# A change to a kernel

A Trainium2 kernel in raw Bass. Each change is traced through the code before it is run; then its result is given, and at the end why.

## The inputs

The reference program's inputs, by name, type and shape:

~~~text
L0_attn_x: float32 [2, 1024, 128]
L0_attn_Wq: float32 [128, 128]
L0_attn_bq: float32 [128]
L0_attn_Wk: float32 [128, 1024]
L0_attn_bk: float32 [1024]
L0_attn_Wv: float32 [128, 1024]
L0_attn_bv: float32 [1024]
L0_attn_Wo: float32 [1024, 128]
L0_attn_bo: float32 [128]
L0_attn_Wc: float32 [8, 64]
L0_ffn_group_centroids: float32 [8, 128]
L0_ffn_expert_centroids: float32 [32, 128]
L0_ffn_bias: float32 [32]
L0_ffn_wg: float32 [32, 128, 256]
L0_ffn_wu: float32 [32, 128, 256]
L0_ffn_wd: float32 [32, 256, 128]
L0_ffn_sg: float32 [128, 256]
L0_ffn_su: float32 [128, 256]
L0_ffn_sd: float32 [256, 128]
~~~

## The kernel

This version passes the check below. Parts that the changes do not touch are left out, as marked.

~~~python
from contextlib import ExitStack
import concourse.bass as bass
from concourse import mybir
F32 = mybir.dt.float32
F32R = mybir.dt.float32r
BF16 = mybir.dt.bfloat16
U32 = mybir.dt.uint32
I32 = mybir.dt.int32
ALU = mybir.AluOpType
ACT = mybir.ActivationFunctionType
AX = mybir.AxisListType
P = 128
B, T, D = 2, 1024, 128
NT = B * T // P
HT = T // P
E, G, K = 32, 8, 4
EG = E // G
KG = G // 2
HID = 256
HC = HID // P
CAP = int(B * T / E * K * 1.25)
PAIR = 2 * CAP
PT = PAIR // P
NPAIR = E // 2
SLOTS = E * CAP
SKIP = 2 * SLOTS
DX = D + 8
X_TOK, X_EXP = D, D + 1
RES = K * B * T
LAYER = 2 * RES
NH, LAT, HD = 16, 64, 8
HG = 4
NG = NH // HG
RW = 32
R0 = 2
VW = LAT + 1
SCALE = 1.0 / 8.0
NEG = -1.0e30
C_ID, C_TRI, C_CS, C_CT, C_I8, C_I32 = 0, 128, 256, 384, 512, 520
C_SQ, C_LQ, C_SK, C_LK, C_S2, C_L2, C_EPS, C_ONE = 552, 553, 554, 555, 556, 557, 558, 560
C_TOK, C_EID, C_K, C_N = 688, 704, 709, 713
ROWS = [(i, c, min(512, (i + 1) * P) if c == 0 else (i - 3) * P) for i in range(HT) for c in range(1 + i // 4)]
NS = 2 * len(ROWS)
CHUNKS = [(j, j * P, 512 - j * P, 0) for j in range(4)] + \
         [(j, max(512, j * P), 1024 - max(512, j * P), 1) for j in range(8)]
NC = len(CHUNKS)
SLOT = HG * NC
AT_QK, AT_SPLIT, AT_LN, AT_TR, AT_SC, AT_READ, AT_CNT, AT_S0 = 0, 2, 3, 10, 14, 16, 16, 18
AT_MAX, AT_MT, AT_QC = AT_S0 + NS, AT_S0 + NS + 2, AT_S0 + NS + 3
G_COMB, G_LN1, G_LN0, G_ROUTE = 0, 1, NG, NG + 1
def score_bank(f):
    return 2 if f == 2 else 6
def program(nc, x, Wq, bq, WkT, bk, Wv, bv, Wo, bo, WcT, gcen, ecen, ebias, wg, wu, wd, sg, su, sd, consts, out):
    xbuf = nc.dram_tensor("xbuf", [SLOTS, DX], F32).ap()
    ybuf = nc.dram_tensor("ybuf", [RES, D], F32).ap()
    x_t = x.rearrange("b (n p) d -> p (b n) d", p=P)
    out_t = out.rearrange("b (n p) d -> p (b n) d", p=P)
    with ExitStack() as ctx:
        def sb(name, shape, dt=F32):
            return ctx.enter_context(nc.sbuf_tensor(name, shape, dt))
        def sem(name):
            return ctx.enter_context(nc.semaphore(name))
        PS = ctx.enter_context(nc.psum_tensor("PS", [P, 8, 512], F32))
        def flat(b0, n):
            return PS[:, b0:b0 + n, :].rearrange("p b n -> p (b n)")
# ... lines 66 to 71 left out
        xs = sb("xs", [P, NT, D])
# ... lines 73 to 104 left out
        gate = sb("gate", [P, 2, HT * K])
# ... lines 106 to 113 left out
        yg = sb("yg", [P, HT, K, D])
# ... lines 115 to 137 left out
        M = sb("M", [P, HT, HG, RW])
# ... lines 139 to 141 left out
        area_v = sb("area_v", [P, HT * NH * VW + P - VW])
        def parts(area, first, *shapes):
            views, at = [], first
            for shape, pattern, sizes in shapes:
                v = area[:, at:at + shape]
                views.append(v.rearrange(pattern, **sizes) if pattern else v)
                at += shape
            assert at <= area.shape[1]
            return views
# ... lines 151 to 166 left out
        wgt, wut, wdt, xe = [wgt0, wgt1], [wut0, wut1], [wdt0, wdt1], [xe0, xe1]
        oh, pc, geq = parts(yg[:].rearrange("p t k d -> p (t k d)"), 0, *[(HT * K * E, "p (n e) -> p n e", dict(e=E))] * 2,
                            (HT * KG * G, "p (n e) -> p n e", dict(e=G)))
        yT = parts(area_v, 0, (T, None, None), (T, None, None))
        s_const = sem("s_const")
        s_x = sem("s_x")
        s_cen = sem("s_cen")
        s_w = sem("s_w")
        s_zero = sem("s_zero")
        s_fill = sem("s_fill")
        s_filly = sem("s_filly")
        s_cst = sem("s_cst")
        s_dve = sem("s_dve")
        s_act = sem("s_act")
        s_cn = sem("s_cn")
# ... lines 182 to 189 left out
        xnT_ps = sem("xnT_ps")
        xnT_ready = sem("xnT_ready")
        nrm_ready = sem("nrm_ready")
        sc_ready = sem("sc_ready")
# ... lines 194 to 197 left out
        cum_ready = sem("cum_ready")
        slot_ready = sem("slot_ready")
        scat = sem("scat")
        sh_gu = sem("sh_gu")
# ... lines 202 to 216 left out
        y_out = [sem(f"y_out{j}") for j in range(2)]
        gath = [sem(f"gath{t}") for t in range(HT)]
        comb = sem("comb")
        v_ps = sem("v_ps")
        v_a = sem("v_a")
# ... lines 222 to 243 left out
        N_W = 13 * 16
        @block.sync
        def _(sp):
            sp.dma_start(cst[:], consts).then_inc(s_const, 16)
            for h in range(4):
                sp.dma_start(xs[:, 4 * h:4 * h + 4, :], x_t[:, 4 * h:4 * h + 4, :]).then_inc(s_x, 16)
            sp.dma_start(cen[0:G, :], gcen).then_inc(s_cen, 16)
            sp.dma_start(cen[G:G + E, :], ecen).then_inc(s_cen, 16)
# ... lines 252 to 256 left out
            for k in range(4):
                sp.dma_start(xb_flat[:, k * zrow:(k + 1) * zrow], zt[:, 0:zrow]).then_inc(s_fill, 16)
            sp.dma_start(sgw[:], sg).then_inc(s_w, 16)
            sp.dma_start(suw[:], su).then_inc(s_w, 16)
            sp.dma_start(sdw[:], sd.rearrange("(c p) d -> p c d", p=P)).then_inc(s_w, 16)
            sp.dma_start(wkT, WkT).then_inc(s_w, 16)
            sp.dma_start(wq_in[:].rearrange("p h d -> p (h d)"), Wq).then_inc(s_w, 16)
            sp.dma_start(wv_in[:], Wv).then_inc(s_w, 16)
            sp.dma_start(wo_in[:], Wo.rearrange("(c p) d -> p c d", p=P)).then_inc(s_w, 16)
            for a in range(2):
                sp.dma_start(wcT[a * LAT:(a + 1) * LAT, a, :], WcT).then_inc(s_w, 16)
            sp.dma_start(bq2[:].rearrange("a h d -> a (h d)"), bq).then_inc(s_w, 16)
            sp.dma_start(bk2[:], bk).then_inc(s_w, 16)
            sp.dma_start(bvc[:], bv).then_inc(s_w, 16)
            sp.dma_start(bor[:], bo.rearrange("(a n) -> a n", a=1)).then_inc(s_w, 16)
            yb_flat = ybuf.rearrange("(p c) d -> p (c d)", p=P)
            for k in range(2):
                sp.dma_start(yb_flat[:, k * HG * T:(k + 1) * HG * T], zt).then_inc(s_filly, 16)
            def pair_in(L, n, j):
                if L or not isinstance(n, int) or n >= 2:
                    sp.wait_ge(y_sb, n * 2 + 2 * NPAIR * L)
                sp.dma_start(wgt[j], wg[bass.ds(n * 2, 2)].rearrange("e p h -> p e h")).then_inc(w_in[j], 16)
                sp.dma_start(wut[j], wu[bass.ds(n * 2, 2)].rearrange("e p h -> p e h")).then_inc(w_in[j], 16)
                for a in range(2):
                    sp.dma_start(wdt[j][:, a], wd[bass.ds(n * 2 + a, 1)].rearrange("e (c p) d -> p (e c) d", p=P))\
                        .then_inc(w_in[j], 16)
                sp.wait_ge(scat, 64 * 16 * (L + 1))
                sp.dma_start(xe[j], xbuf[bass.ds(n * PAIR, PAIR)].rearrange("(c p) d -> p c d", p=P)).then_inc(x_in[j], 16)
            def expert_pairs(L):
                for j in range(2):
                    pair_in(L, j, j)
                with sp.Fori(0, NPAIR // 2 - 1) as it:
                    for j in range(2):
                        pair_in(L, it * 2 + (j + 2), j)
            def results(L, H, t):
                if t == 0:
                    for j in range(2):
                        sp.wait_ge(y_out[j], 16 * PT * NPAIR // 2 * (L + 1))
                if 2 * L + H > 0:
                    sp.wait_ge(comb, (2 * L + H - 1) * HT + t + 1)
                tile = H * HT + t
                sp.dma_start(yg[:, t], ybuf[tile * P * K:(tile + 1) * P * K].rearrange("(p k) d -> p k d", k=K))\
                    .then_inc(gath[t], 16)
            expert_pairs(0)
            for t in range(HT):
# ... lines 302 to 315 left out
            for t in range(NT):
                if t < HT:
                    results(1, 1, t)
                sp.wait_ge(comb, NT + t + 1)
                sp.dma_start(out_t[:, t, :], xs[:, t, :]).then_inc(s_out, 16)
            sp.wait_ge(s_out, 16 * NT)
        @block.gpsimd
        def _(pool):
            for k in range(2):
                nc.gpsimd.memset(Kz[k][:].rearrange("p h t -> p (h t)").bitcast(F32), 0.0).then_inc(s_zero, 1)
            def scatter(L, H, lo, hi):
                pool.wait_ge(slot_ready, 2 * L + H + 1)
                pool.wait_ge(s_fill, 16 * 4)
                for t in range(lo, hi):
                    for k in range(K):
                        pool.indirect_dma_start(
                            xbuf[:, :], bass.IndirectOffsetOnAxis(ap=sidx[:, H, t * K + k:t * K + k + 1], axis=0),
                            xn[:, H * HT + t, :], None, bounds_check=SLOTS - 1, oob_is_err=False).then_inc(scat, 16)
            def results(L):
                pool.wait_ge(s_filly, 32)
                if L:
                    pool.wait_ge(comb, NT)
                with pool.Fori(0, NPAIR // 2) as it:
                    for j in range(2):
                        pool.wait_ge(y_sb, it * 4 + (2 * NPAIR * L + 2 * j + 4))
                        pool.sem_inc(y_begun, 1)
                        for t in range(PT):
                            pool.indirect_dma_start(
                                ybuf[:, :], bass.IndirectOffsetOnAxis(ap=yidx[:, j, t:t + 1], axis=0),
                                yo[j][:, t, :], None, bounds_check=RES - 1, oob_is_err=False).then_inc(y_out[j], 16)
# ... lines 346 to 352 left out
        def _(act):
# ... lines 354 to 357 left out
            nc.scalar.activation(csq[:, 1:2], csq[:, 0:1], ACT.Sqrt).then_inc(s_cn, 1)
            def ln_std_dev(r):
                act.wait_ge(ln_stat, r + 1)
                nc.scalar.activation(std[:], mv[:, :, 1], ACT.Sqrt, bias=cst[:, C_EPS:C_EPS + 1]).then_inc(ln_std, 1)
            def ln_scaled(r, H, norms):
                for q in range(2):
                    act.wait_ge(xnT_ps, 2 * r + q + 1)
                    nc.scalar.activation(xnT[:, H * T + 512 * q:H * T + 512 * q + 512], PS[:, q, :], ACT.Copy)\
                        .then_inc(xnT_ready, 1)
                if norms:
                    for t in range(HT):
                        act.wait_ge(xn_ready, HT * r + t + 1)
                        ins = nc.scalar.activation(sqj[:], xn[:, H * HT + t, 0:D], ACT.Square,
                                                   accum_out=ssq[:, t:t + 1])
                        ins.then_inc(s_act, 1)
                        n_act[0] += 1
                        act.wait_ge(s_act, n_act[0])
                    nc.scalar.activation(nrm[:, H, :], ssq[:], ACT.Sqrt).then_inc(nrm_ready, 1)
            n_act = [1]
            def gates(f):
                act.wait_ge(gd_ready, f + 1)
                nc.scalar.activation(ge[:, f % 2], gd[:, f % 2], ACT.Exp).then_inc(ge_ready, 1)
            def shared(L):
                for q in range(4):
                    for c in range(HC):
                        n = 8 * L + 2 * q + c
                        act.wait_ge(sh_gu, n + 1)
                        if n >= 4:
                            act.wait_ge(sh_h, n - 3)
                        nc.scalar.activation(sil[q % 2][:, c, :], PS[:, 2 + c, :], ACT.Silu).then_inc(sh_sil, 1)
            def experts(L):
                with act.Fori(0, NPAIR // 2) as it:
                    for j in range(2):
                        act.wait_ge(xeT_ps, it * 2 + (NPAIR * L + j + 1))
                        nc.scalar.activation(xeT[j][:], flat(0, 2)[:, 0:PAIR], ACT.Copy).then_inc(xeT_sb, 1)
                        for a in range(2):
                            for c in range(HC):
                                act.wait_ge(gu_ready, it * 8 + (4 * NPAIR * L + 4 * j + 2 * a + c + 1))
                                act.wait_ge(h_ready, it * 8 + (4 * NPAIR * L + 4 * j + 2 * a + c + 1))
                                nc.scalar.activation(sil[a][:, c, 0:CAP], PS[:, 2 + c, 0:CAP], ACT.Silu)\
                                    .then_inc(sil_ready, 1)
            def qk_round(Gi):
                for q, col in ((0, C_SQ), (1, C_SK)):
                    act.wait_ge(qk_ps, 2 * Gi + q + 1)
                    if Gi and q == 0:
                        act.wait_ge(qc_ready, Gi)
                    if Gi and q == 1:
                        act.wait_ge(kz_ready, 16 * HG * Gi)
                    nc.scalar.activation((Qn, Kn)[q][:], flat(2 * q, 2), ACT.Identity,
                                         scale=cst[:, col:col + 1]).then_inc(tq_ready, 1)
            def values(b):
                if b:
                    act.wait_ge(wo_ps, HT)
                for j in range(HT):
                    act.wait_ge(v_ps, HT * b + j + 1)
                    nc.scalar.activation(vs[:, j, 0:8, 0:LAT], PS[:, 2 * (j % 2), :].rearrange("p (h l) -> p h l", l=LAT),
                                         ACT.Copy).then_inc(v_a, 1)
            def heads(Gi):
                for n in range(SLOT):
                    N = SLOT * Gi + n
                    if n == AT_QK + 1 and Gi + 1 < B * NG:
                        qk_round(Gi + 1)
                    if n == AT_TR + 1 and Gi == G_LN1:
                        ln_scaled(3, 1, False)
                    if n == AT_TR + 1 and Gi == G_LN0:
                        ln_scaled(4, 0, True)
                    if n == AT_LN + 1 and Gi in (G_LN1, G_LN0):
                        ln_std_dev({G_LN1: 3, G_LN0: 4}[Gi])
                    if n == AT_S0 and Gi == G_ROUTE:
                        gates(2)
                    w = CHUNKS[n % NC][2]
                    act.wait_ge(st_ready, N + 1)
                    if N >= 4:
                        act.wait_ge(pv_done, N - 3)
                    nc.scalar.activation(pT[:, N % 4, 0:w], PS[:, 4 + N % 2, 0:w], ACT.Exp).then_inc(exp_done, 1)
            def out_rows(b):
                for i in range(HT):
                    n = HT * b + i
                    act.wait_ge(yt_ps, n + 1)
                    if n >= 2:
                        act.wait_ge(wo_ps, n - 1)
                    nc.scalar.activation(yT[i % 2][:, 0:512], PS[:, 2 * (i % 2), :], ACT.Copy).then_inc(yt_a, 1)
            for r, H, norms in ((0, 0, True), (1, 1, True)):
                ln_std_dev(r)
                ln_scaled(r, H, norms)
            gates(0)
            gates(1)
            shared(0)
            experts(0)
            ln_std_dev(2)
            ln_scaled(2, 0, False)
            for b in range(B):
                values(b)
                if b == 0:
                    qk_round(0)
                for g in range(NG):
                    heads(NG * b + g)
                out_rows(b)
            ln_std_dev(5)
            ln_scaled(5, 1, True)
            gates(3)
            shared(1)
            experts(1)
        @block.vector
        def _(dve):
            n_dve = [0]
            def link(ins):
                n_dve[0] += 1
                ins.then_inc(s_dve, 1)
                dve.wait_ge(s_dve, n_dve[0])
            tt, ts, stt = nc.vector.tensor_tensor, nc.vector.tensor_scalar, nc.vector.scalar_tensor_tensor
            nc.vector.memset(wcT[:], 0.0).then_inc(s_zero, 1)
            nc.vector.memset(M[:], 0.0)
            nc.vector.memset(mxp[:], -3.0e38)
            nc.vector.memset(wqx[:], 0.0)
            nc.vector.memset(wkx[:], 0.0)
            nc.vector.memset(bqf[:], 0.0)
            link(nc.vector.memset(bkf[:], 0.0))
            nc.vector.memset(bkf[:, :, 0:R0], 1.0)
            nc.vector.memset(ones2[:].bitcast(F32), 1.0)
            nc.vector.memset(xn[:, :, D:DX], 0.0)
            nc.vector.memset(st[:], 0.0)
            nc.vector.memset(mv[:], 0.0).then_inc(h_ready, 2)
            nc.vector.memset(rn[:], 0.0).then_inc(y_sb, 2)
            nc.vector.memset(rec[:], 0.0).then_inc(y_ps, 2)
            nc.vector.memset(gsum[:], 0.0)
            nc.vector.memset(mxm[:], 0.0)
            dve.wait_ge(s_const, 16)
            nc.vector.tensor_copy(identb[:], ident)
# ... lines 487 to 493 left out
            link(nc.vector.reciprocal(csq[:, 3:4], csq[:, 2:3]))
            ts(cenn[:], cen[:], csq[:, 3:4], None, ALU.mult).then_inc(s_cnn, 1)
            dve.wait_ge(s_ct, 1)
            nc.vector.tensor_copy(cenT[:], PS[:, 6, 0:G + E]).then_inc(s_ctc, 1)
            def fold():
                dve.wait_ge(s_w, N_W)
                dve.wait_ge(s_wk, 1)
                for r in range(3):
                    c = slice(R0 + HD * r, R0 + HD * r + HD)
                    ts(wqx[:, :, c], wq_in[:], SCALE, None, ALU.mult)
                    ts(bqf[:, :, c], bq2[:], SCALE, None, ALU.mult)
                    nc.vector.tensor_copy(wkx[:, :, c], PS[:, 6, 0:P].rearrange("p (h d) -> p h d", d=HD))
                    link(nc.vector.tensor_copy(bkf[:, :, c], PS[0:2, 7, 0:P].rearrange("p (h d) -> p h d", d=HD)))
                nc.vector.tensor_copy(brow[:], PS[0:1, 7, P:2 * P])
                for src, dst in ((bqf, bqx), (bkf, bkx)):
                    f = src[:].rearrange("p h r -> p (h r)")
                    link(ts(bqs[:].bitcast(F32R), f, cst[0:2, C_S2:C_S2 + 1], None, ALU.mult))
                    link(stt(dst[:], f, cst[0:2, C_L2:C_L2 + 1], bqs[:], ALU.mult, ALU.add))
                nc.vector.memset(rstd[:], 0.0).then_inc(s_ax, 1)
            def ln(r, H):
                t0 = H * HT
                for t in range(HT):
                    ins = nc.vector.bn_stats(st[:, t, :], xs[:, t0 + t, :])
                link(ins)
                for t in range(HT):
                    ins = nc.vector.bn_aggr(mv[:, t, :], st[:, t, :])
                ins.then_inc(ln_stat, 1)
                dve.wait_ge(ln_std, r + 1)
                link(nc.vector.reciprocal(rstd[:], std[:]))
                if r >= 2:
                    dve.wait_ge(scat, 64 * 16)
                for t in range(HT):
                    ts(xn[:, t0 + t, 0:D], xs[:, t0 + t, :], mv[:, t, 0:1], rstd[:, t:t + 1], ALU.subtract, ALU.mult)\
                        .then_inc(xn_ready, 1)
            def route_scores(f, H):
                bank = score_bank(f)
                dve.wait_ge(nrm_ready, f + 1)
                link(ts(rn[:], nrm[:, H, :], 1e-12, None, ALU.max))
                link(nc.vector.reciprocal(rn[:], rn[:]))
                dve.wait_ge(sc_ready, f + 1)
                sc = PS[:, bank, 0:HT * (G + E)].rearrange("p (t n) -> p t n", n=G + E)
                link(tt(gs[:], sc[:, :, 0:G], rn[:].unsqueeze(2).broadcast_to([P, HT, G]), ALU.mult))
                tt(es[:], sc[:, :, G:G + E], rn[:].unsqueeze(2).broadcast_to([P, HT, E]), ALU.mult).then_inc(sc_read, 1)
            def route_choice(f, H):
                dve.wait_ge(sc_read, f + 1)
                link(tt(es[:], es[:], ebb[:].unsqueeze(1).broadcast_to([P, HT, E]), ALU.add))
                for t in range(HT):
                    ins = nc.vector.max(v8[:, t, :], gs[:, t, :])
# ... lines 542 to 546 left out
                link(tt(geq[:], cst[:, C_I8:C_I8 + G].unsqueeze(1).broadcast_to([P, HT * KG, G]),
                        idf[:].rearrange("p t k -> p (t k)").unsqueeze(2).broadcast_to([P, HT * KG, G]), ALU.is_equal))
                link(nc.vector.tensor_reduce(gm[:], geq[:].rearrange("p (t k) g -> p t g k", k=KG), AX.X, ALU.add))
                ts(pen[:], gm[:], 1.0e9, -1.0e9, ALU.mult, ALU.add)
                gmf = gm[:].rearrange("p t g -> p (t g)").unsqueeze(2).broadcast_to([P, HT * G, EG])
                pnf = pen[:].rearrange("p t g -> p (t g)").unsqueeze(2).broadcast_to([P, HT * G, EG])
                mkf = mk[:].rearrange("p t (g e) -> p (t g) e", e=EG)
                link(tt(mkf, es[:].rearrange("p t (g e) -> p (t g) e", e=EG), gmf, ALU.mult))
                link(tt(mkf, mkf, pnf, ALU.add))
                for t in range(HT):
                    ins = nc.vector.max(v8[:, t, :], mk[:, t, :])
# ... lines 558 to 565 left out
                with nc.allow_low_precision("zeros and ones"):
                    nc.vector.tensor_reduce(sel[:, H * HT:H * HT + HT, :], oh[:].rearrange("p (t k) e -> p t e k", k=K),
                                            AX.X, ALU.add).then_inc(sel_ready, 1)
            def route_slots(f, H):
                dve.wait_ge(ge_ready, f + 1)
                link(nc.vector.tensor_reduce(gsum[:], ge[:, H], AX.X, ALU.add))
                link(nc.vector.reciprocal(gsum[:], gsum[:]))
                tt(ge[:, H], ge[:, H], gsum[:].unsqueeze(2).broadcast_to([P, HT, K]), ALU.mult)
                dve.wait_ge(cum_ready, f + 1)
                cnt = PS[:, score_bank(f) + 1, H * HT * E:(H + 1) * HT * E].rearrange("p (t e) -> p t e", e=E)
                link(tt(pc[:].rearrange("p (t k) e -> p t k e", k=K), oh[:].rearrange("p (t k) e -> p t k e", k=K),
                        cnt.unsqueeze(2).broadcast_to([P, HT, K, E]), ALU.mult))
                link(nc.vector.tensor_reduce(pos[:], pc[:], AX.X, ALU.add))
                ts(over[:], pos[:], float(CAP), float(SKIP), ALU.is_gt, ALU.mult)
                ts(keep[:], pos[:], float(CAP), 0.5, ALU.is_le, ALU.mult)
                link(stt(slf[:], eif[:].rearrange("p t k -> p (t k)"), float(CAP), pos[:], ALU.mult, ALU.add))
                nc.vector.tensor_copy(xn[:, H * HT:H * HT + HT, X_EXP:X_EXP + K], eif[:])
                ts(xn[:, H * HT:H * HT + HT, X_TOK], cst[:, C_TOK + H * HT:C_TOK + H * HT + HT],
                   float(LAYER * (f // 2)), None, ALU.add)
                link(tt(gate[:, H, :], ge[:, H].rearrange("p t k -> p (t k)"), keep[:], ALU.mult))
                stt(sidx[:, H, :], slf[:], -1.0, over[:], ALU.add, ALU.add).then_inc(slot_ready, 1)
            def shared(L):
                for q in range(4):
                    for c in range(HC):
                        n = 8 * L + 2 * q + c
                        dve.wait_ge(sh_sil, n + 1)
                        if n >= 4:
                            dve.wait_ge(sh_y, (n - 4) // 2 + 1)
                        tt(hb[q % 2][:, c, :], sil[q % 2][:, c, :], PS[:, 4 + c, :], ALU.mult).then_inc(sh_h, 1)
                    if q:
                        shared_x(L, q - 1)
                shared_x(L, 3)
            def shared_x(L, q):
                dve.wait_ge(sh_y, 4 * L + q + 1)
                xq = xs[:, 4 * q:4 * q + 4, :].rearrange("p t d -> p (t d)")
                stt(xq, PS[:, 6 + q % 2, :], 0.5, xq, ALU.mult, ALU.add).then_inc(sh_x, 1)
            def result_rows(L, it, j):
                def step(i):
                    return it * 8 + (4 * NPAIR * L + 4 * j + i)
                dve.wait_ge(x_in[j], it * 16 + (16 * NPAIR // 2 * L + 16))
                tt(hit[:], xe[j][:, :, X_EXP:X_EXP + K], eid[:].unsqueeze(2).broadcast_to([P, PT, K]), ALU.is_equal)\
                    .then_inc(idx_step, 1)
                dve.wait_ge(idx_step, step(1))
                ts(eid[:], eid[:], 2.0, None, ALU.add)
                tt(hit[:], hit[:], cst[:, C_K:C_K + K].unsqueeze(1).broadcast_to([P, PT, K]), ALU.mult).then_inc(idx_step, 1)
                dve.wait_ge(idx_step, step(2))
                nc.vector.tensor_reduce(kth[:], hit[:], AX.X, ALU.add).then_inc(idx_step, 1)
                dve.wait_ge(idx_step, step(3))
                if L or not isinstance(it, int) or it:
                    dve.wait_ge(y_out[j], it * (16 * PT) + 16 * PT * NPAIR // 2 * L)
                stt(yidx[:, j, :], kth[:], float(LAYER * (L + 1)), xe[j][:, :, X_TOK], ALU.add, ALU.subtract)\
                    .then_inc(idx_step, 1)
                dve.wait_ge(idx_step, step(4))
            def experts(L):
                link(nc.vector.tensor_copy(eid[:], cst[:, C_EID:C_EID + PT]))
                two_pairs(L, 0)
                with dve.Fori(0, NPAIR // 2 - 1) as it:
                    two_pairs(L, it + 1)
            def two_pairs(L, it):
                for j in range(2):
                    for a in range(2):
                        for c in range(HC):
                            dve.wait_ge(sil_ready, it * 8 + (4 * NPAIR * L + 4 * j + 2 * a + c + 1))
                            if c == 0:
                                dve.wait_ge(y_ps, it * 4 + (2 * NPAIR * L + 2 * j + a) + 1)
                            tt(hb[a][:, c, 0:CAP], sil[a][:, c, 0:CAP], PS[:, 4 + c, 0:CAP], ALU.mult)\
                                .then_inc(h_ready, 1)
                    result_rows(L, it, j)
                    for a in range(2):
                        dve.wait_ge(y_ps, it * 4 + (2 * NPAIR * L + 2 * j + a + 3))
                        ya = PS[:, 6 + a, 0:3 * D].rearrange("p (t d) -> p t d", d=D)
                        if a == 0:
                            nc.vector.tensor_copy(yo[j][:, 0:2, :], ya[:, 0:2, :])
                            nc.vector.tensor_copy(yo[j][0:64, 2, :], ya[0:64, 2, :]).then_inc(y_sb, 1)
                        else:
                            nc.vector.tensor_copy(yo[j][64:P, 2, :], ya[64:P, 0, :])
                            nc.vector.tensor_copy(yo[j][:, 3:5, :], ya[:, 1:3, :]).then_inc(y_sb, 1)
            def combine(L, H):
                for t in range(HT):
                    dve.wait_ge(gath[t], 16 * (2 * L + H + 1))
                    xt = xs[:, H * HT + t, :]
                    for k in range(K):
                        ins = stt(xt, yg[:, t, k, :], gate[:, H, t * K + k:t * K + k + 1], xt, ALU.mult, ALU.add)
                        if k < K - 1:
                            link(ins)
                    ins.then_inc(comb, 1)
                dve.wait_ge(comb, HT * (2 * L + H + 1))
            def qk_parts(Gi):
                for q, (dst, col) in enumerate(((Qn, C_LQ), (Kn, C_LK))):
                    dve.wait_ge(tq_ready, 2 * Gi + q + 1)
                    stt(dst[:], flat(2 * q, 2), cst[:, col:col + 1], dst[:].bitcast(F32), ALU.mult, ALU.add)\
                        .then_inc(qk_split, 1)
            def row_max(Gi, s):
                i, c, w = ROWS[s // 2]
                hp = s % 2
                dve.wait_ge(s_ready, NS * Gi + s + 1)
                nc.vector.tensor_reduce(mxp[:, i, c, 2 * hp:2 * hp + 2], PS[:, 2 * hp:2 * hp + 2, 0:w], AX.X, ALU.max)\
                    .then_inc(smax, 1)
            def max_parts(Gi):
                dve.wait_ge(smax, NS * Gi + NS)
                link(tt(mxm[:], mxp[:, :, 0, :], mxp[:, :, 1, :], ALU.max))
                if Gi:
                    dve.wait_ge(mt_ready, Gi)
                link(ts(M[:, :, :, 0].bitcast(F32R), mxm[:], -1.0, None, ALU.mult))
                stt(M[:, :, :, 1].bitcast(F32R), mxm[:], -1.0, M[:, :, :, 0], ALU.mult, ALU.subtract)\
                    .then_inc(m_ready, 1)
            def q_with_max(Gi):
                dve.wait_ge(mt_ready, Gi + 1)
                tt(Qc[Gi % 2][:], flat(0, 2), Qn[:].bitcast(F32), ALU.add).then_inc(qc_ready, 1)
            def normalise(Gi, hh, half):
                X = HG * Gi + hh
                dve.wait_ge(pv_done, SLOT * Gi + NC * hh + (4 if half == 0 else NC))
                o = PS[:, 6 + half, :].rearrange("p (t l) -> p t l", l=P)
                link(nc.vector.reciprocal(rec[:, half], o[:, :, LAT:VW]))
                h = (Gi % NG) * HG + hh
                tt(os_[:, 4 * half:4 * half + 4, h * LAT:(h + 1) * LAT], o[:, :, 0:LAT],
                   rec[:, half].broadcast_to([P, 4, LAT]), ALU.mult).then_inc(norm_done, 1)
            def values(b):
                if b:
                    dve.wait_ge(wo_ps, HT)
                nc.vector.memset(area_v[:, HT * NH * VW:], 0.0)
                nc.vector.memset(vs[:, :, :, LAT:VW], 1.0)
                for j in range(HT):
                    dve.wait_ge(v_ps, HT * b + j + 1)
                    nc.vector.tensor_copy(vs[:, j, 8:16, 0:LAT],
                                          PS[:, 2 * (j % 2) + 1, :].rearrange("p (h l) -> p h l", l=LAT)).then_inc(v_d, 1)
            def heads(Gi):
                for n in range(SLOT):
                    if n % NC == 6:
                        normalise(Gi, n // NC, 0)
                    if n % NC == 2 and n > NC:
                        normalise(Gi, n // NC - 1, 1)
                    if Gi + 1 < B * NG:
                        if n == AT_SPLIT:
                            qk_parts(Gi + 1)
                        if AT_S0 <= n < AT_MAX:
                            row_max(Gi + 1, n - AT_S0)
                        if n == AT_MAX:
                            max_parts(Gi + 1)
                        if n == AT_QC:
                            q_with_max(Gi + 1)
                    if n == AT_LN:
                        if Gi == G_COMB:
                            combine(0, 1)
                        if Gi == G_LN1:
                            ln(3, 1)
                        if Gi == G_LN0:
                            ln(4, 0)
                        if Gi == G_ROUTE:
                            route_choice(2, 0)
                    if n == AT_READ and Gi == G_LN0:
                        route_scores(2, 0)
                    if n == AT_READ and Gi == G_ROUTE:
                        route_slots(2, 0)
                normalise(Gi, HG - 1, 1)
            def out_rows(b):
                for i in range(HT):
                    n = HT * b + i
                    dve.wait_ge(yt_ps, n + 1)
                    if n >= 2:
                        dve.wait_ge(wo_ps, n - 1)
                    nc.vector.tensor_copy(yT[i % 2][:, 512:1024], PS[:, 2 * (i % 2) + 1, :]).then_inc(yt_d, 1)
                    if i:
                        add_x(b, i - 1)
                add_x(b, HT - 1)
                dve.wait_ge(wo_x, HT * (b + 1))
            def add_x(b, i):
                dve.wait_ge(wo_ps, HT * b + i + 1)
                xt = xs[:, HT * b + i, :]
                tt(xt, PS[:, 6 + i % 2, 0:D], xt, ALU.add).then_inc(wo_x, 1)
            dve.wait_ge(s_x, 64)
            ln(0, 0)
            ln(1, 1)
            for f in range(2):
                for step in (route_scores, route_choice, route_slots):
                    step(f, f)
            fold()
            shared(0)
            experts(0)
            combine(0, 0)
            ln(2, 0)
            for b in range(B):
                values(b)
                if b == 0:
                    qk_parts(0)
                    for s in range(NS):
                        row_max(0, s)
                    max_parts(0)
                    q_with_max(0)
                for g in range(NG):
                    heads(NG * b + g)
                out_rows(b)
            ln(5, 1)
            for step in (route_scores, route_choice, route_slots):
                step(3, 1)
            shared(1)
            experts(1)
            combine(1, 0)
            combine(1, 1)
        @block.tensor
        def _(pe):
            mm = nc.tensor.matmul
            def ln(r, H):
                for q in range(2):
                    for t in range(4):
                        tile = 4 * q + t
                        pe.wait_ge(xn_ready, HT * r + tile + 1)
                        ins = nc.tensor.transpose(PS[:, q, t * P:(t + 1) * P], xn[:, H * HT + tile, 0:D], ident)
                    ins.then_inc(xnT_ps, 1)
            def scores(f, r, H):
                pe.wait_ge(xnT_ready, 2 * r + 2)
                for t in range(HT):
                    c0 = (H * HT + t) * P
                    ins = mm(PS[:, score_bank(f), t * (G + E):(t + 1) * (G + E)], xnT[:, c0:c0 + P], cenT[:], start=True, stop=True)
                ins.then_inc(sc_ready, 1)
            def counts(f, H):
                pe.wait_ge(sel_ready, f + 1)
                t0, t1 = H * HT, H * HT + HT
                def cols(a, b):
                    return PS[:, score_bank(f) + 1, a * E:b * E]
                for j in range(t1 - 1):
                    a = max(j + 1, t0)
                    mm(cols(a, t1).rearrange("p (t e) -> p t e", e=E), onesb[:],
                       sel[:, j:j + 1, :].broadcast_to([P, t1 - a, E]), start=(j == 0), stop=False, skip_group_check=True)
                mm(cols(t0, t1), trib[:], sel[:, t0:t1, :].rearrange("p t e -> p (t e)"), start=False, stop=True,
                   skip_group_check=True).then_inc(cum_ready, 1)
            def shared(L):
                def down(q):
                    pe.wait_ge(sh_h, 8 * L + 2 * q + 2)
                    if q >= 2:
                        pe.wait_ge(sh_x, 4 * L + q - 1)
                    for c in range(HC):
                        for t in range(4):
                            ins = mm(PS[:, 6 + q % 2, t * D:(t + 1) * D], hb[q % 2][:, c, t * P:(t + 1) * P], sdw[:, c, :],
                                     start=(c == 0 and t == 0), stop=(c == HC - 1), skip_group_check=True)
                    ins.then_inc(sh_y, 1)
                for q in range(4):
                    for c in range(HC):
                        n = 8 * L + 2 * q + c
                        if q:
                            pe.wait_ge(sh_h, n - 1)
                        rhs = xnT[:, 512 * q:512 * q + 512]
                        mm(PS[:, 2 + c, :], sgw[:, c * P:(c + 1) * P], rhs, start=True, stop=True)
                        mm(PS[:, 4 + c, :], suw[:, c * P:(c + 1) * P], rhs, start=True, stop=True).then_inc(sh_gu, 1)
                    if q:
                        down(q - 1)
                down(3)
            def experts(L):
                pe.wait_ge(sh_x, 4 * L + 4)
                with pe.Fori(0, NPAIR // 2) as it:
                    for j in range(2):
                        pe.wait_ge(x_in[j], it * 16 + (16 * NPAIR // 2 * L + 16))
                        for t in range(PT):
                            ins = nc.tensor.transpose(flat(0, 2)[:, t * P:(t + 1) * P], xe[j][:, t, 0:D], ident)
                        ins.then_inc(xeT_ps, 1)
                        pe.wait_ge(w_in[j], it * 64 + (64 * NPAIR // 2 * L + 64))
                        pe.wait_ge(xeT_sb, it * 2 + (NPAIR * L + j + 1))
                        for a in range(2):
                            gate_up(L, it, j, a)
                            if a:
                                down(L, it, j, 0)
                        down(L, it, j, 1)
            def gate_up(L, it, j, a):
                rhs = xeT[j][:, a * CAP:(a + 1) * CAP]
                for c in range(HC):
                    pe.wait_ge(h_ready, it * 8 + (4 * NPAIR * L + 4 * j + 2 * a + c + 1))
                    mm(PS[:, 2 + c, 0:CAP], wgt[j][:, a, c * P:(c + 1) * P], rhs, start=True, stop=True)
                    mm(PS[:, 4 + c, 0:CAP], wut[j][:, a, c * P:(c + 1) * P], rhs, start=True, stop=True)\
                        .then_inc(gu_ready, 1)
            def down(L, it, j, a):
                pe.wait_ge(y_sb, it * 4 + (2 * NPAIR * L + 2 * j + a + 1))
                tiles = ((0, P, 0, 0), (P, P, 0, 1), (2 * P, 64, 0, 2)) if a == 0 else \
                    ((64, P, 0, 1), (64 + P, P, 0, 2), (0, 64, 64, 0))
                for c in range(HC):
                    pe.wait_ge(h_ready, it * 8 + (4 * NPAIR * L + 4 * j + 2 * a + c + 3))
                    for n, (col, m, p0, t) in enumerate(tiles):
                        ins = mm(PS[p0:p0 + m, 6 + a, t * D:(t + 1) * D], hb[a][:, c, col:col + m], wdt[j][:, a, c, :],
                                 start=(c == 0 and n == 0) , stop=(c == HC - 1), skip_group_check=True)
                ins.then_inc(y_ps, 1)
            def values(b):
                for j in range(HT):
                    if j >= 2:
                        pe.wait_ge(v_a, HT * b + j - 1)
                        pe.wait_ge(v_d, HT * b + j - 1)
                    for c in range(2):
                        ins = mm(PS[:, 2 * (j % 2) + c, :], xnT[:, (HT * b + j) * P:(HT * b + j + 1) * P],
                                 wv_in[:, 512 * c:512 * c + 512], start=True, stop=True)
                    ins.then_inc(v_ps, 1)
                pe.wait_ge(v_a, HT * (b + 1))
                pe.wait_ge(v_d, HT * (b + 1))
            def qk(Gi):
# ... lines 857 to 859 left out
                if Gi == G_LN1 + 2:
                    pe.wait_ge(xnT_ready, 8)
                gc = slice(g * HG * RW, (g + 1) * HG * RW)
                for q, (w, bias) in enumerate(((wqx, bqx), (wkx, bkx))):
                    for c in range(2):
                        o = PS[:, 2 * q + c, :]
                        mm(o, w[:].rearrange("p h r -> p (h r)")[:, gc], xnT[:, b * T + 512 * c:b * T + 512 * c + 512],
                           start=True, stop=False)
                        ins = mm(o, bias[:, gc], ones2[:], start=False, stop=True)
                    ins.then_inc(qk_ps, 1)
            def s_rows(Gi, s):
                i, c, w = ROWS[s // 2]
                hp = s % 2
                if s == 0:
                    if Gi == G_LN1 + 1:
                        pe.wait_ge(xnT_ready, 8)
                    if Gi == G_LN0 + 1:
                        pe.wait_ge(sc_read, 3)
                    if Gi == G_ROUTE + 1:
                        pe.wait_ge(slot_ready, 3)
                    pe.wait_ge(qk_split, 2 * Gi + 2)
                    pe.wait_ge(kz_ready, 16 * HG * (Gi + 1))
# ... lines 882 to 884 left out
                for hh in range(2):
                    o = PS[:, 2 * hp + hh, 0:w]
                    ins = mm(o, Qn[:, i * P:(i + 1) * P], Kz[Gi % 2][:, 2 * hp + hh, 512 * c:512 * c + w],
                             start=True, stop=not diag)
                    if diag:
                        ins = mm(o[:, w - P:w], identb[:], causS[:], start=False, stop=True)
                ins.then_inc(s_ready, 1)
            def max_rows(Gi):
                pe.wait_ge(m_ready, Gi + 1)
                for i in range(HT):
                    ins = nc.tensor.transpose(flat(0, 2)[:, i * P:(i + 1) * P], M[:, i].rearrange("p h r -> p (h r)"), ident)
                ins.then_inc(mt_ready, 1)
            def s_cols(Gi, n):
                N = SLOT * Gi + n
                j, t0, w, _ = CHUNKS[n % NC]
                if N >= 2:
                    pe.wait_ge(exp_done, N - 1)
                diag = t0 == j * P
                o = PS[:, 4 + N % 2, 0:w]
                ins = mm(o, Kz[Gi % 2][:, n // NC, j * P:(j + 1) * P], Qc[Gi % 2][:, t0:t0 + w], start=True, stop=not diag)
                if diag:
                    ins = mm(o[:, 0:P], identb[:], causT[:], start=False, stop=True)
                ins.then_inc(st_ready, 1)
            def pv(Gi, n):
                N = SLOT * Gi + n
                j, t0, w, half = CHUNKS[n % NC]
                X = HG * Gi + n // NC
                first = n % NC == (0 if half == 0 else 4)
                if first and X:
                    pe.wait_ge(norm_done, 2 * X - 1 + half)
                pe.wait_ge(exp_done, N + 1)
                h = (Gi % NG) * HG + n // NC
                for k in range(w // P):
                    i = t0 // P + k
                    ins = mm(PS[:, 6 + half, (i % 4) * P:(i % 4 + 1) * P], pT[:, N % 4, k * P:(k + 1) * P],
                             area_v[:, (j * NH + h) * VW:(j * NH + h) * VW + P],
                             start=(first and k == 0), stop=(i == j), skip_group_check=True)
                ins.then_inc(pv_done, 1)
            def heads(Gi):
                pe.wait_ge(qc_ready, Gi + 1)
                for n in range(SLOT):
# ... lines 926 to 932 left out
                            s_rows(Gi + 1, n - AT_S0)
                        if n == AT_MT:
                            max_rows(Gi + 1)
                    if n == AT_TR and Gi in (G_LN1, G_LN0):
                        pe.wait_ge(qk_split, 2 * Gi + 4)
                        ln(*{G_LN1: (3, 1), G_LN0: (4, 0)}[Gi])
                    if n == AT_SC and Gi == G_LN0:
                        scores(2, 4, 0)
                    if n == AT_CNT and Gi == G_ROUTE:
                        pe.wait_ge(qk_split, 2 * Gi + 4)
                        counts(2, 0)
                pv(Gi, SLOT - 2)
                pv(Gi, SLOT - 1)
            def out_rows(b):
                pe.wait_ge(norm_done, 2 * NH * (b + 1))
                for i in range(HT):
                    n = HT * b + i
                    if i >= 2:
                        pe.wait_ge(yt_a, n - 1)
                        pe.wait_ge(yt_d, n - 1)
                    for c in range(8):
                        ins = nc.tensor.transpose(flat(2 * (i % 2), 2)[:, c * P:(c + 1) * P], os_[:, i, c * P:(c + 1) * P], ident)
                    ins.then_inc(yt_ps, 1)
                    if i:
                        out_proj(b, i - 1)
                out_proj(b, HT - 1)
                pe.wait_ge(wo_x, HT * (b + 1))
            def out_proj(b, i):
                n = HT * b + i
                pe.wait_ge(yt_a, n + 1)
                pe.wait_ge(yt_d, n + 1)
                if i >= 2:
                    pe.wait_ge(wo_x, n - 1)
                o = PS[:, 6 + i % 2, 0:D]
                mm(o, cst[0:1, C_ONE:C_ONE + P], brow[:], start=True, stop=False)
                for c in range(8):
                    ins = mm(o, yT[i % 2][:, c * P:(c + 1) * P], wo_in[:, c, :], start=False, stop=(c == 7))
                ins.then_inc(wo_ps, 1)
            pe.wait_ge(s_const, 16)
            pe.wait_ge(s_cst, 1)
            pe.wait_ge(s_cnn, 1)
            nc.tensor.transpose(PS[:, 6, 0:G + E], cenn[:], ident[0:G + E, 0:G + E]).then_inc(s_ct, 1)
            pe.wait_ge(s_w, N_W)
            pe.wait_ge(s_ctc, 1)
            ln(0, 0)
            scores(0, 0, 0)
            ln(1, 1)
            pe.wait_ge(sc_read, 1)
            scores(1, 1, 1)
            counts(0, 0)
            counts(1, 1)
            pe.wait_ge(slot_ready, 2)
            wc2 = wcT[:].rearrange("p a d -> p (a d)")
            for c in range(8):
                mm(PS[:, 6, c * 2 * HD:(c + 1) * 2 * HD], wkT[:, c * P:(c + 1) * P], wc2, start=True, stop=True)
                mm(PS[0:2, 7, c * 2 * HD:(c + 1) * 2 * HD], bk2[:, c, :], wc2, start=True, stop=True)
            mm(PS[0:1, 7, P:2 * P], cst[0:1, C_ONE:C_ONE + 1], bor[:], start=True, stop=False)
            for c in range(8):
                ins = mm(PS[0:1, 7, P:2 * P], bvc[:, c:c + 1], wo_in[:, c, :], start=False, stop=(c == 7))
            ins.then_inc(s_wk, 1)
            pe.wait_ge(s_ax, 1)
            shared(0)
            experts(0)
            ln(2, 0)
            pe.wait_ge(xnT_ready, 6)
            for b in range(B):
                values(b)
                if b == 0:
                    qk(0)
                    for s in range(NS):
                        s_rows(0, s)
                    max_rows(0)
                for g in range(NG):
                    heads(NG * b + g)
                out_rows(b)
            ln(5, 1)
            scores(3, 5, 1)
            counts(3, 1)
            pe.wait_ge(slot_ready, 4)
            shared(1)
            experts(1)
_INS = ['L0_attn_x', 'L0_attn_Wq', 'L0_attn_bq', 'L0_attn_Wk', 'L0_attn_bk', 'L0_attn_Wv', 'L0_attn_bv', 'L0_attn_Wo',
        'L0_attn_bo', 'L0_attn_Wc', 'L0_ffn_group_centroids', 'L0_ffn_expert_centroids', 'L0_ffn_bias', 'L0_ffn_wg',
        'L0_ffn_wu', 'L0_ffn_wd', 'L0_ffn_sg', 'L0_ffn_su', 'L0_ffn_sd']
def shape_constants():
    import numpy as np
    c = np.zeros((P, C_N), np.float32)
    p, q = np.arange(P)[:, None], np.arange(P)[None, :]
    c[:, C_ID:C_ID + P] = p == q
    c[:, C_TRI:C_TRI + P] = p <= q
    c[:, C_CS:C_CS + P] = np.where(q > p, NEG, 0.0)
    c[:, C_CT:C_CT + P] = np.where(p > q, NEG, 0.0)
    c[:, C_I8:C_I8 + G] = np.arange(G)
    c[:, C_I32:C_I32 + E] = np.arange(E)
# ... lines 1027 to 1039 left out
def layouts(inputs):
    import numpy as np
    a = {n: np.asarray(inputs[n]) for n in _INS[1:10]}
    pairs = NH * LAT // P
    return {
        'L0_attn_bq': np.stack([a['L0_attn_bq']] * 2),
        'L0_attn_Wk': a['L0_attn_Wk'].T.reshape(pairs, P, D).transpose(1, 0, 2).reshape(P, -1),
        'L0_attn_bk': np.stack([a['L0_attn_bk'].reshape(pairs, P).T] * 2, axis=2),
        'L0_attn_bv': a['L0_attn_bv'].reshape(pairs, P).T,
        'L0_attn_Wc': a['L0_attn_Wc'].T,
    }
def kernel(**inputs):
# ... lines 1052 to 1058 left out
    for name in _INS:
        a = _np.ascontiguousarray(laid.get(name, inputs[name]))
        arrays[f"in_{name}_dram"] = a
        args.append(nc.dram_tensor(f"in_{name}_dram", a.shape, _mybir.dt.from_np(a.dtype), kind="ExternalInput").ap())
    arrays["in_consts_dram"] = shape_constants()
    args.append(nc.dram_tensor("in_consts_dram", (P, C_N), _mybir.dt.float32, kind="ExternalInput").ap())
    args.append(nc.dram_tensor("out_0_dram", (B, T, D), _mybir.dt.float32, kind="ExternalOutput").ap())
# ... lines 1066 to 1069 left out
~~~

## The check

Each version is built for the chip and then run in the instruction-level simulator with its race detector on. The run must end, and the outputs must be finite and agree with the reference within bounds. A version can fail by a data race, a semaphore race, a deadlock, NaN or inf, wrong values, a read of memory that it has not written, or a refusal by the build. The simulator fills memory that was never written with NaN and refuses most reads of bytes that still belong to an earlier tile.

## Change 1, to the kernel above

~~~diff
--- before.py
+++ after.py
@@ -437,11 +437,10 @@
                     if n >= 2:
                         act.wait_ge(wo_ps, n - 1)
                     nc.scalar.activation(yT[i % 2][:, 0:512], PS[:, 2 * (i % 2), :], ACT.Copy).then_inc(yt_a, 1)
-            for r, H, norms in ((0, 0, True), (1, 1, True)):
-                ln_std_dev(r)
-                ln_scaled(r, H, norms)
-            gates(0)
-            gates(1)
+            for H in range(2):
+                ln_std_dev(H)
+                ln_scaled(H, H, True)
+                gates(H)
             shared(0)
             experts(0)
             ln_std_dev(2)
@@ -641,14 +640,21 @@
                             nc.vector.tensor_copy(yo[j][64:P, 2, :], ya[64:P, 0, :])
                             nc.vector.tensor_copy(yo[j][:, 3:5, :], ya[:, 1:3, :]).then_inc(y_sb, 1)
             def combine(L, H):
-                for t in range(HT):
-                    dve.wait_ge(gath[t], 16 * (2 * L + H + 1))
-                    xt = xs[:, H * HT + t, :]
+                for t0 in range(0, HT, 4):
+                    first = n_dve[0] + 1
                     for k in range(K):
-                        ins = stt(xt, yg[:, t, k, :], gate[:, H, t * K + k:t * K + k + 1], xt, ALU.mult, ALU.add)
-                        if k < K - 1:
-                            link(ins)
-                    ins.then_inc(comb, 1)
+                        for t in range(t0, t0 + 4):
+                            if k == 0:
+                                dve.wait_ge(gath[t], 16 * (2 * L + H + 1))
+                            else:
+                                dve.wait_ge(s_dve, first + 4 * (k - 1) + t - t0)
+                            xt = xs[:, H * HT + t, :]
+                            ins = stt(xt, yg[:, t, k, :], gate[:, H, t * K + k:t * K + k + 1], xt, ALU.mult, ALU.add)
+                            if k < K - 1:
+                                ins.then_inc(s_dve, 1)
+                                n_dve[0] += 1
+                            else:
+                                ins.then_inc(comb, 1)
                 dve.wait_ge(comb, HT * (2 * L + H + 1))
             def qk_parts(Gi):
                 for q, (dst, col) in enumerate(((Qn, C_LQ), (Kn, C_LK))):
@@ -734,9 +740,8 @@
                 xt = xs[:, HT * b + i, :]
                 tt(xt, PS[:, 6 + i % 2, 0:D], xt, ALU.add).then_inc(wo_x, 1)
             dve.wait_ge(s_x, 64)
-            ln(0, 0)
-            ln(1, 1)
             for f in range(2):
+                ln(f, f)
                 for step in (route_scores, route_choice, route_slots):
                     step(f, f)
             fold()
@@ -972,15 +977,17 @@
             pe.wait_ge(s_cst, 1)
             pe.wait_ge(s_cnn, 1)
             nc.tensor.transpose(PS[:, 6, 0:G + E], cenn[:], ident[0:G + E, 0:G + E]).then_inc(s_ct, 1)
-            pe.wait_ge(s_w, N_W)
             pe.wait_ge(s_ctc, 1)
             ln(0, 0)
             scores(0, 0, 0)
+            counts(0, 0)
+            pe.wait_ge(xnT_ready, 2)
             ln(1, 1)
             pe.wait_ge(sc_read, 1)
             scores(1, 1, 1)
-            counts(0, 0)
+            pe.wait_ge(slot_ready, 1)
             counts(1, 1)
+            pe.wait_ge(s_w, N_W)
             pe.wait_ge(slot_ready, 2)
             wc2 = wcT[:].rearrange("p a d -> p (a d)")
             for c in range(8):
~~~

### Trace

1. Hunks in order.
 - ACT: the two-trip loop becomes `ln_std_dev(H)`, `ln_scaled(H, H, True)`, `gates(H)`. It touches std, xnT, ssq, nrm, ge, ln_std, xnT_ready, nrm_ready and ge_ready.
 - DVE `combine`: four tiles are interleaved. It touches xs, yg, gate, s_dve, n_dve, gath and comb.
 - DVE main: `ln(f, f)` moves inside the routing loop. It touches st, mv, rstd, xn, ln_stat and xn_ready.
 - PE prologue: the `s_w` wait moves down and `counts(0, 0)` moves up. New waits are `xnT_ready, 2` and `slot_ready, 1`. It touches PSUM banks 0, 1, 6 and 7.

2. ACT hunk: can the early `gates(0)` close a cycle? Walk the first trip.
 - DVE `ln(0, 0)` increments ln_stat to 1. ACT writes std and sets ln_std to 1. DVE emits xn_ready 1..8.
 - PE `ln(0,0)` needs only those and sets xnT_ps to 2. ACT copies banks 0 and 1 (xnT_ready 2), squares eight tiles, sets nrm_ready to 1, then stops at `gd_ready` 1.
 - PE `scores(0,0,0)` waits for xnT_ready 2, gives sc_ready 1, then `counts(0,0)` waits for sel_ready 1.
 - DVE `route_scores(0)` needs nrm_ready 1 and sc_ready 1, both reached. The printed waits of `route_choice(0)` need sc_read 1 only. Its end gives sel_ready 1. The gd write and the `gd_ready` increment lie in left-out lines of `route_choice`.
 - ACT then gives ge_ready 1, PE gives cum_ready 1, and `route_slots(0)` finishes with slot_ready 1.

3. Second trip: DVE `ln(1,1)` gives ln_stat 2.
 - ACT is past `gates(0)` and gives ln_std 2; DVE gives xn_ready 9..16.
 - PE passes `xnT_ready, 2`, transposes tiles 8..15, and waits for xnT_ready 4 inside `scores(1,1,1)`. Its `sc_read, 1` was met in trip one.
 - `slot_ready, 1` was also met in trip one; `counts(1,1)` waits for sel_ready 2 from `route_choice(1)`. `route_slots(1)` needs ge_ready 2 and cum_ready 2.
 - At the end slot_ready is 2 and PE goes on to `s_w, N_W`, fed by SP alone: 3 + 4 + 2 + 4 = 13 DMAs of 16, which is 13*16. No cycle appears.

4. Buffers reused across the trips. Does ACT overwrite std while DVE still reads it?
 - `ln_std_dev(1)` waits for ln_stat 2. DVE issues that bn_aggr only after `link(nc.vector.reciprocal(rstd[:], std[:]))` of trip one was waited for.
 - mv: DVE rewrites it in `ln(1,1)`. The ACT read of mv ended before ln_std 1, which DVE waited for. The DVE reads by the xn `ts` precede many linked route instructions.
 - rstd is rewritten after those same links. rn is rewritten in `route_scores(1)`, and its last reader incremented sc_read, which `route_choice(0)` waits for.
 - ssq: the first Square of trip two follows the Sqrt reading ssq in one queue, and the `gd_ready` wait has a DVE chain behind nrm_ready 1. That Sqrt is therefore finished.

5. `xn` is now partly shared with the scatter. slot_ready 1 frees `scatter(0, 0, ...)`, which reads `xn[:, t, :]` for tiles 0..7, while `ln(1,1)` writes `xn[:, 8+t, 0:D]`. `route_slots(1)` writes X_EXP and X_TOK at tiles 8..15, and sidx is indexed by H. The bytes are disjoint.

6. PSUM banks 6 and 7.
 - Bank 6: the cenT transpose is read by DVE before s_ctc, which PE waits for. `scores(0)` is read by `route_scores(0)`, and sc_read 1 comes from its last reader, with the earlier one linked. `scores(1)` waits for it.
 - Bank 7: `counts(0,0)` fills columns 0..255. `j=0` has a=1 and start=True; the triangular product then adds on tiles 1..7 and overwrites tile 0, whose bits are clear.
 - `counts(1,1)` writes columns 256..511 of the same bank, and its first product clears the whole bank's bits; the Trainium skill's PSUM page says these are bits only, not data. Could DVE be reading `cnt` of H=0 then? A same-bank access from two engines is a collision even on disjoint columns.
 - `pe.wait_ge(slot_ready, 1)` stands before it, and slot_ready is incremented after the linked `tt(pc...)` that reads cnt. That line closes it.
 - `counts(1,1)` reads sel tiles 0..15, and sel_ready 2 follows both writes.

7. Banks 0 and 1: `ln(1,1)` overwrites them after `xnT_ready, 2`, which ACT increments on both copies. ACT and PE do not meet.

8. The moved `s_w` wait: who writes what PE now reads earlier?
 - ident comes with `s_const`. cenn is covered by s_cnn and cenT by s_ctc. xn and sel have their own semaphores.
 - onesb and trib have their writers left out. PE still waits for `s_cst`, `s_cnn` and sel_ready before using them, and no constant listed under s_w is either of those.
 - wkT, wcT, bk2, bvc, bor and wo_in are first read after the wait's new place. sgw, suw and sdw are used in `shared(0)`, later still.
 - Could wkT, apparently a view, overlay a routing buffer that may now be written before its DMA lands? It must hold its data from that DMA until after slot_ready 2, which in the version before also came after both routings. An overlap with a buffer written by routing would already have destroyed it there. So none exists.

9. `combine`, first block, with n_dve = n, so first = n+1.
 - k=0: t=0..3 wait on gath[0..3] and increment s_dve to n+1..n+4.
 - k=1, t=0 waits for `first + 4*0 + 0` = n+1, the (k=0, t=0) product; t=3 waits for n+4.
 - k=2, t=2 waits for first+4+2 = n+7, which is (k=1, t=2). k=3, t=3 waits for first+8+3 = n+12, the twelfth and last increment.
 - n_dve is n+12, matching the semaphore, so the next `link` waits for the right value. Block t0=4 starts at n+13.

10. Can other increments meet these waits? Every s_dve increment shown comes from DVE, and the Trainium skill calls that engine's queue strict FIFO, so n+1 cannot stand for a later tile. Each read of xt follows the wait on that tile's previous write, so the stale same-engine read is excluded.

11. comb order: k=3 runs t=0..3, then the second block 4..7, so comb still rises in tile order. SP's `comb` waits of t+1 remain right, and yg[t] is refilled only after its last reader.
 - Does the first comb now need gath[1..3] that SP has not issued? In the final loop, `results(1,1,0)` waits for comb 17, which needs gath[0..3] at 48 from `results(1,0,·)`. Those, and `results(0,·,t)`, lie in left-out lines headed by `for t in range(HT):`. Were both halves issued within one trip, SP would wait on comb 1 without having issued gath[1]. The printed lines do not show that, though they do not exclude it.
 - For t≥8, combine(1,1) needs gath 64, all issued in trips 0..7, none of which waits beyond comb 24. combine(1,0) supplies those.

12. Weighing: no fault is found. The riskiest access is PE's write to bank 7 in `counts(1,1)` against DVE's read of the first half's counts, closed by `pe.wait_ge(slot_ready, 1)`. The residual risk is a hang in the unseen SP order of result loads. The forecast is a pass.

Verdict before the run: it passes the check (chance of passing: 91 in 100).

### Result

The version passed the check.

## Why change 1 passed

A near version failed with a data race:

~~~text
RaceCondition: Single-core race (core 0)
READ(xs) without proper synchronization with prior op WRITE(xs) which is DVE instruction #443, but this READ is only synchronized with DVE instructions through #442.
Prior Instruction I-2960 : DVE TensorScalarPtr wait:S[s_dve]>=64 out=[dt.float32@xs_set+128:[[2048, 128], [1, 128]]] in=[dt.float32@yg_set+768:[[4096, 128], [1, 128]], dt.float32@gate_set+6:[[64, 128], [1, 1]], dt.float32@xs_set+128:[[2048, 128], [1, 128]]] op0=AluOpType.mult reverse0=False op1=AluOpType.add reverse1=False apply_transpose=False is_tensor_scalar_addr=False is_scalar_tensor_tensor=True is_tensor_tensor_scan=False negate_second_output=False  update:S[s_dve]++1
[cut]
~~~

From that version to this one:

~~~diff
--- before.py
+++ after.py
@@ -642,4 +642,5 @@
             def combine(L, H):
                 for t0 in range(0, HT, 4):
+                    first = n_dve[0] + 1
                     for k in range(K):
                         for t in range(t0, t0 + 4):
@@ -647,5 +648,5 @@
                                 dve.wait_ge(gath[t], 16 * (2 * L + H + 1))
                             else:
-                                dve.wait_ge(s_dve, n_dve[0] - 3)
+                                dve.wait_ge(s_dve, first + 4 * (k - 1) + t - t0)
                             xt = xs[:, H * HT + t, :]
                             ins = stt(xt, yg[:, t, k, :], gate[:, H, t * K + k:t * K + k + 1], xt, ALU.mult, ALU.add)
~~~

The easiest place to break is the last trip of `combine`. With `k == K - 1` the `stt` increments `comb`, so `n_dve` stops while `t` still advances.

Take n as the count on entry. The k=2 products raise `s_dve` to n+9 through n+12. At k=3 tiles 0 to 3 need n+9, n+10, n+11 and n+12. `first + 4 * (k - 1) + t - t0`, with `first` = n+1, gives exactly those.

The near version waited for `n_dve[0] - 3`. That is right for k=1 and k=2, where `n_dve` rises with each instruction. At k=3 it stays n+9 for every tile.

The message fits. `xs_set+128` is tile 1. `yg_set+768` and `gate_set+6` are t=1, k=2. Its wait for 64 is n+6, so n is 58 and this write raises `s_dve` to 68. The k=3 read of tile 1 would wait only for 67, one instruction short: through #442, not #443. The reader's line is cut, so that read is the likely partner.

The rule comes from the skill's VectorE page, which says the DRAIN does not make a same-engine read-after-write safe, and from the message, in which the checker demands the same. In the kernel before the change, `link(ins)` waited after each product but a tile's last.

The trace in hindsight. The forecast was right. Steps 9 and 10 decided it: step 9 computed the wait at k=3, t=3 as n+12, the trip where a count taken from `n_dve` goes wrong. The recount agrees: 13 `s_w` transfers, `comb` 17 and 24, `gath` 48 and 64.

Step 10's sentence about each read of xt covers k=1 to 3; k=0 waits only on `gath[t]`, and the trace did not follow that chain to earlier writers of `xs`.

Steps 2 (`gd_ready`), 8 (writers of `onesb`, `trib`; placement of `wkT`) and 11 (SP's result loads) rested on left-out lines. The pass settles step 11's hang doubt and shows no race in the others in the simulator; a chip was not run.

To carry over. When a chain of same-engine updates is interleaved over tiles and its last step signals another semaphore, compute the wait value for every tile of that last step: a value taken relative to a running count stops advancing there.
